# Two cross-attentions, quantised convolutional feed-forward and eight-expert mixture over four batches

A Trainium2 kernel in raw Bass, and a series of changes to it. Each change is traced through the code, then its result is given.

Each of four batches passes through attention with masks over 154 keys, a quantised feed-forward with a three-tap convolution, a second attention and a routed mixture of eight experts. The expert work of batch b - 1 is spread over turn b at named points: `EXPERT_STEPS` gives each point its share of 32 hidden and 32 output steps, and `EXPERT_ADDS` names the point where the vector engine adds each expert to `y_sum`. The tensor engine writes products into eight PSUM banks, the scalar engine applies the table functions, the vector engine does norms, maxima and sums, and the pool engine shares the elementwise work. Each engine runs its own in-order stream, and absolute semaphore counts from `Signal.at(b, k)` order the engines against each other and the vector engine against itself.

## The inputs

The reference program's inputs, by name, type and shape:

~~~text
x: float32 [4, 512, 128]
ctx_1024: float32 [4, 154, 128]
mask_BxSxS2_bk1: bool [4, 512, 154]
L0_ffn_w1: float32 [512, 128]
L0_ffn_conv_w: float32 [512, 1, 3]
L0_ffn_conv_b: float32 [512]
L0_ffn_w2: float32 [128, 512]
L1_xattn_Wq: float32 [128, 128]
L1_xattn_bq: float32 [128]
L1_xattn_Wk: float32 [128, 128]
L1_xattn_bk: float32 [128]
L1_xattn_Wv: float32 [128, 128]
L1_xattn_bv: float32 [128]
L1_xattn_Wo: float32 [128, 128]
L1_xattn_bo: float32 [128]
L1_ffn_centroids: float32 [8, 128]
L1_ffn_Wp: float32 [128, 128]
L1_ffn_bp: float32 [128]
L1_ffn_W1: float32 [8, 128, 512]
L1_ffn_b1: float32 [8, 512]
L1_ffn_W2: float32 [8, 512, 128]
L1_ffn_b2: float32 [8, 128]
~~~

## The kernel

This version passes the check below. Parts that the changes do not touch are left out, as marked.

~~~python
from contextlib import ExitStack
import numpy as np
import concourse.bass as bass
from concourse import mybir
F32 = mybir.dt.float32
F16 = mybir.dt.float16
U8 = mybir.dt.uint8
U32 = mybir.dt.uint32
ALU = mybir.AluOpType
ACT = mybir.ActivationFunctionType
AX_X = mybir.AxisListType.X
P = 128
BATCH, SEQ, D = 4, 512, 128
KEYS = 154
HEADS, HD = 16, 8
GROUPS, PER_GROUP = 4, 4
TILES = SEQ // P
REST = KEYS - P
QUAD = 32
HIDDEN = 512
CH = HIDDEN // P
EXPERTS = 8
ROUND = 12582912.0
W1_SCALE = 256.0
MASKED = -10000.0
LN_EPS = 1e-5
RING = 16
PAIRS = (CH + 1) * GROUPS // 2
I32 = mybir.dt.int32
RSQRT_GUESS = 1597463007
NEWTON = 3
LN_STEPS = 3 + 3 * NEWTON
CENTROID_STEPS = 7 + 3 * NEWTON
DISTANCE_STEPS = 18 + 2 + 3 * NEWTON
RANK_STEPS = DISTANCE_STEPS + 2 + 3 * NEWTON + 2 + 2 * TILES
ROUTE_STEPS = RANK_STEPS + 10
MAX_HEADS = ((0, 3), (3, 3), (6, 3), (9, 3), (12, 2), (14, 2))
EXPERT_STEPS = {"max0_0": (1, 0), "max0_1": (1, 0), "max0_3": (1, 0), "max0_4": (1, 0), "max0_6": (1, 0),
                "max0_7": (0, 1), "max0_9": (0, 1), "shift0": (0, 1), "bias": (0, 1), "quant": (5, 4), "conv": (6, 5),
                "hq": (3, 3), "norm2": (4, 2), "query1": (2, 2), "max1_0": (1, 0), "max1_1": (1, 1), "max1_3": (1, 0),
                "max1_4": (0, 1), "max1_5": (0, 1), "max1_6": (1, 0), "max1_7": (0, 1), "max1_9": (1, 0),
                "exp1": (0, 4), "out1": (1, 0), "copied1": (1, 0), "norm3": (0, 4)}
HIDDEN_STEPS, OUTPUT_STEPS = {}, {}
for _kind, _steps in enumerate((HIDDEN_STEPS, OUTPUT_STEPS)):
    _at = 0
    for _name, _n in EXPERT_STEPS.items():
        _steps[_name] = range(_at, _at + _n[_kind])
        _at += _n[_kind]
    assert _at == EXPERTS * (CH, TILES)[_kind]
EXPERT_ADDS = {name: range(e, e + 1) for e, name in
               enumerate(("quant", "steps", "conv", "hq", "query1", "shift1", "exp1", "norm3"))}
LATE = 3
class Signal:
    def __init__(self, sem, per, first=0):
        self.sem, self.per, self.first = sem, per, first
    def at(self, b, k):
        return b * self.per + (k + self.first)
def build(nc, x, ctxt, ctx_km, mask_tm, mask_t, w1t, conv_w, conv_b, w2t, wq_t, bq, wk_t, bk_col, wv_t, kv_bias_in,
          wo_t, bo, cent, wp, wpt, bp, bp_col, moe_w1, moe_b1, moe_w2, moe_b2, ident_in, blocks_in, iota_in, out):
    with ExitStack() as ctx:
        def sb(name, shape, dt=F32):
            return ctx.enter_context(nc.sbuf_tensor(name, shape, dt))
        def sem(name):
            return ctx.enter_context(nc.semaphore(name))
        def sig(name, per, first=0):
            return Signal(sem(name), per, first)
        ident = sb("ident", [P, P])
        ident16 = sb("ident16", [P, P], F16)
        mask_diag = sb("mask_diag", [P, P], F16)
        ones = sb("ones", [P, P])
        head_blocks = sb("head_blocks", [P, HEADS])
        iota8 = sb("iota8", [P, EXPERTS])
        bit_w1 = sb("bit_w1", [P, HIDDEN], F16)
        bit_w2 = sb("bit_w2", [P, CH, D], F16)
# ... lines 75 to 156 left out
        h_whole = o_t
        hq = sb("hq", [P, TILES, HIDDEN], F16)
        hq_t = sb("hq_t", [P, TILES, CH, P], F16)
        x_hi = sb("x_hi", [P, SEQ], F16)
# ... lines 161 to 175 left out
        ps = ctx.enter_context(nc.psum_tensor("ps", [P, 8 * 512], F32))
        def bank(i, n=1):
            return ps[:, 512 * i:512 * (i + n)]
        def bank16(i):
            return bank(i).bitcast(F16)
        s_const = sem("s_const_loaded")
        s_bit_w = sem("s_bitnet_weights_loaded")
        s_proj_w = sem("s_projection_weights_loaded")
        s_kv_w = sem("s_key_value_weights_loaded")
        s_exp_w1 = sem("s_expert_w1_loaded")
# ... lines 186 to 242 left out
        tanh = sig("tanh", CH)
        silu = sig("silu_twice", CH)
        h_tr = sig("h_transposed", CH)
        hq_scale = sig("hq_scale", 6)
# ... lines 247 to 274 left out
        def wait(eng, signal, b, k):
            eng.wait_ge(signal.sem, signal.at(b, k))
        block = ctx.enter_context(nc.Block())
        @block.sync
        def _(sp):
# ... lines 280 to 290 left out
            sp.dma_start(cb[:], conv_b).then_inc(s_bit_w, 16)
            sp.wait_ge(s_proj_w, 16 * 10)
            sp.dma_start(ew1_raw.rearrange("p (e f) -> p e f", e=EXPERTS), moe_w1.rearrange("e d f -> d e f")).then_inc(s_exp_w1, 16)
            sp.dma_start(ew2[:], moe_w2.rearrange("e (c p) d -> p e c d", p=P)).then_inc(s_exp_rest, 16)
# ... lines 295 to 310 left out
        def _(pool):
            for n, t in enumerate([*k_main, *k_rest]):
                nc.gpsimd.memset(t[:].rearrange("p a b -> p (a b)").bitcast(F32), 0.0).then_inc(s_pool_set, 1)
            pool.wait_ge(s_const, 32)
            pool.wait_ge(s_memset, 7)
            def square(m):
# ... lines 317 to 341 left out
                if experts:
                    square(b - 1)
                blocks(1, k1_t[:])
                features(1, kv1[:, :, 0:D])
                wait(pool, x2_out, b, TILES)
                nc.gpsimd.tensor_tensor(x2_bo[:], x2[:], bo_s[:].unsqueeze(1).broadcast_to([P, TILES, D]),
                                        ALU.add).then_inc(x2b_out.sem, 1)
            turn(0, False)
            with pool.Fori(1, BATCH) as b:
                turn(b, True)
            square(BATCH - 1)
        @block.scalar
        def _(act):
            act.dma_start(head_blocks[:], blocks_in).then_inc(s_const, 16)
            act.dma_start(ident[:], ident_in).then_inc(s_const, 16)
            act.dma_start(wkv_s[:, 0:D], wk_t).then_inc(s_kv_w, 16)
            act.dma_start(wkv_s[:, D:2 * D], wv_t).then_inc(s_kv_w, 16)
            act.dma_start(bk_s[:], bk_col).then_inc(s_kv_w, 16)
            act.dma_start(kv_bias[:], kv_bias_in).then_inc(s_kv_w, 16)
            act.dma_start(iota8[:], iota_in).then_inc(s_proj_w, 16)
            act.dma_start(wq_s[:], wq_t).then_inc(s_proj_w, 16)
            act.dma_start(bq_s[:], bq.partition_broadcast(P)).then_inc(s_proj_w, 16)
            act.dma_start(wo_s[:], wo_t).then_inc(s_proj_w, 16)
            act.dma_start(bo_s[:], bo.partition_broadcast(P)).then_inc(s_proj_w, 16)
            act.dma_start(wp_c[:, 0:D], wp).then_inc(s_proj_w, 16)
            act.dma_start(wp_t, wpt).then_inc(s_proj_w, 16)
            act.dma_start(zc_bias[:, 0:D], bp.partition_broadcast(P)).then_inc(s_proj_w, 16)
            act.dma_start(bp_s[:], bp_col).then_inc(s_proj_w, 16)
            act.dma_start(cent_s[:], cent).then_inc(s_proj_w, 16)
            def normalised_transposed(m):
                wait(act, xn2_tr, m, 1)
                nc.scalar.activation(xn_t[:], bank(3), ACT.Copy).then_inc(xn2_out.sem, 1)
                nc.scalar.activation(x_hi[:], bank(3), ACT.Copy).then_inc(xn2_out.sem, 1)
            def weights_by_expert(m):
                wait(act, comb_tr, m, 1)
                nc.scalar.activation(comb_t[:], bank(4)[0:EXPERTS, :], ACT.Copy).then_inc(combt_out.sem, 1)
            def gelus(m, steps):
                for n in steps:
                    e, c = divmod(n, CH)
                    wait(act, h_mm, m, n + 1)
                    if e >= 2:
                        wait(act, y_mm, m, e - 1)
                    nc.scalar.activation(hidden[:, e % 2, c], bank(5), ACT.Gelu, bias=eb1[:, n:n + 1],
                                         scale=1.0 / W1_SCALE).then_inc(gelu.sem, 1)
            def bring_table(function):
                nc.scalar.activation(table[:], ones[:, 0:1], function)
            def k_operands(b, l):
# ... lines 389 to 392 left out
                for j in range(PER_GROUP):
                    quad = slice(QUAD * j, QUAD * (j + 1))
                    nc.scalar.activation(k_main[l][quad, j::PER_GROUP, :], src[quad, 0],
                                         ACT.Copy).then_inc(k_ready[l].sem, 1)
                    nc.scalar.activation(k_rest[l][quad, :, quad], src[quad, 1, :, quad],
                                         ACT.Copy).then_inc(k_ready[l].sem, 1)
            def values(b, l, src):
                v_by_head = src.rearrange("p c (h d) -> p c h d", d=HD)
                nc.scalar.activation(v_main[l][:, :, 0:HD], v_by_head[:, 0], ACT.Copy).then_inc(v_ready[l].sem, 1)
                for j in range(PER_GROUP):
                    quad = slice(QUAD * j, QUAD * (j + 1))
                    nc.scalar.activation(v_rest[l][quad, j::PER_GROUP, 0:HD], v_by_head[quad, 1, j::PER_GROUP],
                                         ACT.Copy).then_inc(v_ready[l].sem, 1)
            def q_transposed(b, l):
                wait(act, qh_t[l], b, 1)
                nc.scalar.activation(q_hi_t[:], bank16(2 if l == 0 else 4)[:, 0:SEQ],
                                     ACT.Copy).then_inc(qh_out[l].sem, 1)
            def first_operands(b):
# ... lines 411 to 414 left out
                nc.scalar.activation(k1_t[:], bank(1)[:, 0:KEYS], ACT.Identity,
                                     bias=bk_s[:, 0:1]).then_inc(k1t_out.sem, 1)
                values(b, 0, ctx_k[:])
            def turn(b, experts, last=False):
                def experts_at(point, part=slice(None)):
                    if experts:
                        gelus(b - 1, HIDDEN_STEPS.get(point, range(0))[part])
                def attention(l):
                    wait(act, q_split[l], b, 1)
                    for part in (slice(0, HD), slice(2 * HD, 3 * HD)):
                        nc.scalar.activation(q_feat[:, :, :, part], q_hi[:].rearrange("p t (h d) -> p t h d", d=HD),
                                             ACT.Copy).then_inc(q_hi2[l].sem, 1)
                    def q_operand(t):
                        wait(act, qf_t[l], b, t + 1)
                        nc.scalar.activation(q_op[:, :, t * P:(t + 1) * P],
                                             bank16(4)[:, 0:SEQ].rearrange("p (g k) -> p g k", g=GROUPS),
                                             ACT.Copy).then_inc(q_out[l].sem, 1)
                    for t in range(TILES):
                        for p in range(3):
                            experts_at(f"max{l}_{3 * t + p}")
                            if p == 1 and t >= 1:
                                q_operand(t - 1)
                    bring_table(ACT.Exp)
                    q_operand(TILES - 1)
                    for k in range(PAIRS):
                        wait(act, s_key[l], b, k + 1)
                        if 2 * k + 1 >= RING:
                            wait(act, pv[l], b, (2 * k + 1 - RING) // 5 + 1)
                        slot = 2 * k % RING
                        nc.scalar.activation(probs[:, slot:slot + 2, :],
                                             bank(2 * (k % 2), 2).rearrange("p (c t) -> p c t", c=2),
                                             ACT.Exp).then_inc(exped[l].sem, 1)
                    if experts:
                        bring_table(ACT.Gelu)
                if experts:
                    bring_table(ACT.Gelu)
                    normalised_transposed(b - 1)
                attention(0)
                if experts:
                    weights_by_expert(b - 1)
                else:
                    act.wait_ge(s_exp_w1, 16)
                    nc.scalar.activation(ew1_hi[:].rearrange("p e f -> p (e f)"), ew1_raw, ACT.Copy,
                                         scale=W1_SCALE).then_inc(s_ew1, 1)
                experts_at("quant")
                wait(act, xq_tr, b, 1)
                nc.scalar.activation(xq_t[:], bank16(0)[:, 0:SEQ], ACT.Copy).then_inc(xqt_out.sem, 1)
                wait(act, step_mm, b, 1)
                nc.scalar.activation(step_row[:], bank(4), ACT.Copy).then_inc(step_out.sem, 1)
                experts_at("conv", slice(0, 1))
                for c in range(CH):
                    wait(act, h_scaled, b, c + 1)
                    nc.scalar.activation(h_conv[:, c], h_pad[:, c, 0:SEQ], ACT.Identity, bias=cb[:, c:c + 1],
                                         scale=cw[:, c, 0:1]).then_inc(tap0.sem, 1)
                    if c in (1, 3):
                        experts_at("conv", slice(1 + c // 2, 2 + c // 2))
                for c in range(CH):
                    experts_at("conv", slice(3 + c, 4 + c))
                    wait(act, taps, b, 2 * c + 2)
                    nc.scalar.activation(h_tanh[:, c], h_conv[:, c], ACT.Tanh, scale=0.5).then_inc(tanh.sem, 1)
                k_operands(b, 1)
                experts_at("hq")
                for t in range(TILES):
                    wait(act, hq_whole, b, t + 1)
                    nc.scalar.activation(hq[:, t], h_whole[:, t], ACT.Identity,
                                         bias=minus_round[:, 0:1]).then_inc(hq_out.sem, 1)
                for t in range(TILES):
                    wait(act, hq_tr, b, t + 1)
                    nc.scalar.activation(hq_t[:, t].rearrange("p c k -> p (c k)"), bank16(4)[:, 0:HIDDEN],
                                         ACT.Copy).then_inc(hqt_out.sem, 1)
                experts_at("norm2")
                wait(act, kv_out, b, 1)
                values(b, 1, kv1[:, :, D:2 * D])
                wait(act, xn1_tr, b, 1)
                nc.scalar.activation(xn_t[:], bank(4), ACT.Copy).then_inc(xn1_out.sem, 1)
                experts_at("query1")
                q_transposed(b, 1)
                attention(1)
                experts_at("out1")
                wait(act, a_tr, b, 1)
                nc.scalar.activation(attn_t[:], bank(4), ACT.Copy).then_inc(at_out.sem, 1)
                experts_at("copied1")
                if not last:
                    first_operands(b + 1)
            act.wait_ge(s_memset, 7)
            first_operands(0)
            turn(0, False)
            with act.Fori(1, BATCH - 1) as b:
                turn(b, True)
            turn(BATCH - 1, True, last=True)
            normalised_transposed(BATCH - 1)
            gelus(BATCH - 1, range(CH * LATE))
            weights_by_expert(BATCH - 1)
            gelus(BATCH - 1, range(CH * LATE, CH * EXPERTS))
        @block.vector
        def _(dve):
# ... lines 511 to 519 left out
                nc.vector.memset(k_feat[l][:].rearrange("p c h f -> p (c h f)").bitcast(F32), 0.0).then_inc(s_wabs, 1)
                nc.vector.memset(v_main[l][:], 0.0).then_inc(s_wabs, 1)
                nc.vector.memset(v_rest[l][:], 0.0).then_inc(s_wabs, 1)
            nc.vector.memset(q_feat[:].rearrange("p t h f -> p (t h f)").bitcast(F32), 0.0).then_inc(s_wabs, 1)
            nc.vector.memset(ones[:], 1.0).then_inc(s_wabs, 1)
            nc.vector.memset(h_pad[:, :, 0:SEQ + 2:SEQ + 1], 0.0).then_inc(s_wabs, 1)
            dve.wait_ge(s_wabs, 9)
            for l in range(2):
                shift_part = slice(3 * HD, 3 * HD + 2)
                nc.vector.memset(k_feat[l][:, 0, :, shift_part], 1.0).then_inc(s_wabs, 1)
                nc.vector.memset(v_main[l][:, :, HD:HD + 1], 1.0).then_inc(s_wabs, 1)
                for j in range(PER_GROUP):
                    rows = slice(QUAD * j, QUAD * j + REST)
                    nc.vector.memset(k_feat[l][rows, 1, :, shift_part], 1.0).then_inc(s_wabs, 1)
                    nc.vector.memset(v_rest[l][rows, j::PER_GROUP, HD:HD + 1], 1.0).then_inc(s_wabs, 1)
            dve.wait_ge(s_wabs, 29)
            for n in range(7):
                nc.vector.memset(top[:], 0.0).then_inc(s_memset, 1)
                dve.wait_ge(s_memset, n + 1)
            dve.wait_ge(s_const, 32)
            nc.vector.tensor_copy(ident16[:], ident[:]).then_inc(s_ident, 1)
            nc.vector.tensor_scalar(mask_diag[:], ident[:], MASKED, None, ALU.mult).then_inc(s_ident, 1)
            nc.vector.memset(minus_round[:], -ROUND).then_inc(s_ident, 1)
            def sum_bitnet_weights():
                dve.wait_ge(s_bit_w, 64)
                nc.vector.tensor_reduce(abs_sums[:, 0:1], w1_raw, AX_X, ALU.add,
                                        apply_absolute_value=True).then_inc(s_bit, 1)
                nc.vector.tensor_reduce(abs_sums[:, 1:2], w2_raw, AX_X, ALU.add,
                                        apply_absolute_value=True).then_inc(s_bit, 1)
            def make_bitnet_weights():
                dve.wait_ge(s_wsum, 1)
                nc.vector.tensor_scalar(w_mean[:], bank(7)[:, 0:2], 1.0 / (HIDDEN * D), 1e-5, ALU.mult,
                                        ALU.max).then_inc(s_bit, 1)
                dve.wait_ge(s_bit, 3)
                nc.vector.reciprocal(w_scale[:], w_mean[:]).then_inc(s_bit, 1)
                dve.wait_ge(s_bit, 4)
                nc.vector.reciprocal(w_step[:], w_scale[:]).then_inc(s_bit, 1)
                done = 5
                for n, (raw, bit) in enumerate(((w1_raw, bit_w1[:]), (w2_raw, bit_w2[:].rearrange("p c d -> p (c d)")))):
                    nc.vector.tensor_scalar(raw, raw, w_scale[:, n:n + 1], ROUND, ALU.mult, ALU.add).then_inc(s_bit, 1)
                    dve.wait_ge(s_bit, done + 1)
# ... lines 561 to 569 left out
            def project_centroids():
                dve.wait_ge(s_proj_w, 16 * 10)
                next_centroid_step(nc.vector.tensor_tensor(cent_sq, cent_s[:], cent_s[:], ALU.mult))
                next_centroid_step(nc.vector.tensor_reduce(cent_n[:, 0:1], cent_sq, AX_X, ALU.add))
# ... lines 574 to 656 left out
            def route_weights(m):
# ... lines 658 to 663 left out
                for n in range(2):
                    target = comb[:] if n == 0 else r8[:, 6]
                    then(nc.vector.tensor_tensor(target, all_tokens(iota8[:]), spread(best_f[:, :, n]),
                                                 ALU.is_equal))
                    then(nc.vector.tensor_tensor(target, target, spread(r1[:, 6 + n]), ALU.mult))
                then(nc.vector.tensor_tensor(comb[:], comb[:], r8[:, 6], ALU.add))
                assert step[0] == ROUTE_STEPS, step[0]
            def start_sum(m):
                wait(dve, b2_mm, m, 1)
                wait(dve, stored, m, 0)
                nc.vector.tensor_tensor(y_sum[:], bank(4).rearrange("p (t d) -> p t d", t=TILES), x3[:],
                                        ALU.add).then_inc(y_used.sem, 1)
# ... lines 676 to 683 left out
            def layernorm(b, n, src, dst, shrink=1.0, stats=True):
                if stats:
                    for t in range(TILES):
                        nc.vector.bn_stats(moments[:, t], src[:, t]).then_inc(ln_mom[n].sem, 1)
                wait(dve, ln_mom[n], b, TILES)
                nc.vector.memset(gate[:], 0.0)
                for t in range(TILES):
                    nc.vector.bn_aggr(mean_var[:, t], moments[:, t]).then_inc(ln_mom[n].sem, 1)
                wait(dve, ln_mom[n], b, 2 * TILES)
                count = [0]
                def then(instruction):
                    count[0] += 1
                    instruction.then_inc(ln_rstd[n].sem, 1)
                    wait(dve, ln_rstd[n], b, count[0])
                then(nc.vector.tensor_scalar(newton[:, 0], mean_var[:, :, 1], LN_EPS, shrink, ALU.add, ALU.mult))
                inverse_root(then, newton[:, 0], rstd[:], newton[:, 1])
                assert count[0] == LN_STEPS
                for t in range(TILES):
                    nc.vector.tensor_scalar(dst[:, t], src[:, t], mean_var[:, t, 0:1], rstd[:, t:t + 1],
                                            ALU.subtract, ALU.mult).then_inc(ln_out[n].sem, 1)
                wait(dve, ln_out[n], b, TILES)
# ... lines 705 to 710 left out
            def first_norm(b):
                wait(dve, x_loaded, b, 16)
                layernorm(b, 0, x_in, q_f, shrink=float(HD))
                split_q(b, 0)
# ... lines 715 to 723 left out
            def turn(b, experts, last=False):
                def experts_at(point):
                    if experts:
                        expert_adds(b - 1, EXPERT_ADDS[point])
                def attention(l, meanwhile):
                    for t in range(TILES):
                        for p in range(3):
                            m = 3 * t + p
                            (h0, n), _ = MAX_HEADS[2 * p], MAX_HEADS[2 * p + 1]
                            wait(dve, s_tok[l], b, m + 1)
                            scores = bank(2 * (m % 2), 2).rearrange("p (c x) -> p c x", c=2)[:, :, 0:n * KEYS]
                            nc.vector.tensor_reduce(neg_max[:, t, h0:h0 + 2 * n].rearrange("p (c h) -> p c h", c=2),
                                                    scores.rearrange("p c (h k) -> p c h k", k=KEYS), AX_X, ALU.max,
                                                    negate=True).then_inc(maxed[l].sem, 1)
                        wait(dve, maxed[l], b, 3 * t + 3)
                        nc.vector.tensor_copy(q_feat[:, t, :, 3 * HD], neg_max[:, t]).then_inc(shift[l].sem, 1)
                        wait(dve, shift[l], b, 2 * t + 1)
                        nc.vector.tensor_tensor(q_feat[:, t, :, 3 * HD + 1], neg_max[:, t], q_feat[:, t, :, 3 * HD],
                                                ALU.subtract).then_inc(shift[l].sem, 1)
                    for g in range(GROUPS):
                        for work in meanwhile[g]:
                            work()
                        wait(dve, pv[l], b, g + 1)
                        nc.vector.tensor_copy(o_t[:, g], bank(4 + g % 2)).then_inc(o_out[l].sem, 1)
                    wait(dve, o_tok[l], b, 1)
                    o = bank(0, 4).rearrange("p (s f) -> p s f", f=QUAD)
                    nc.vector.reciprocal(denom[:], o[:, :, HD]).then_inc(attn_out[l].sem, 1)
                    wait(dve, attn_out[l], b, 1)
                    nc.vector.tensor_tensor(attn[:].rearrange("p t (h d) -> p (t h) d", d=HD), o[:, :, 0:HD],
                                            denom[:].unsqueeze(2).broadcast_to([P, TILES * HEADS, HD]),
                                            ALU.mult).then_inc(attn_out[l].sem, 1)
                    wait(dve, attn_out[l], b, 2)
                if experts:
                    low_half(b - 1)
                    projection(b - 1)
                    attention(0, [[lambda: route_distances(b - 1)], [lambda: route_ranks(b - 1)],
                                  [lambda: route_weights(b - 1)], []])
                else:
                    attention(0, [[make_bitnet_weights], [project_centroids], [], []])
                nc.vector.tensor_tensor(x1[:], x_in[:], attn[:], ALU.add).then_inc(x1_out.sem, 1)
                wait(dve, x1_out, b, 1)
# ... lines 765 to 768 left out
                nc.vector.tensor_scalar(top[:], top[:], 1e-5, None, ALU.max).then_inc(xq_scale.sem, 1)
                wait(dve, xq_scale, b, 2)
                nc.vector.reciprocal(a_scale[:], top[:]).then_inc(xq_scale.sem, 1)
                wait(dve, xq_scale, b, 3)
                nc.vector.tensor_scalar(a_scale[:], a_scale[:], 127.0, None, ALU.mult).then_inc(xq_scale.sem, 1)
                wait(dve, xq_scale, b, 4)
                for t in range(TILES):
                    nc.vector.tensor_scalar(x_whole[:, t], xn[:, t], a_scale[:, t:t + 1], ROUND, ALU.mult,
                                            ALU.add).then_inc(xq_out.sem, 1)
                nc.vector.reciprocal(a_step[:], a_scale[:]).then_inc(xq_scale.sem, 1)
                wait(dve, xq_out, b, TILES)
                nc.vector.tensor_scalar(xq[:], x_whole[:], ROUND, None, ALU.subtract).then_inc(xq_out.sem, 1)
                wait(dve, xq_scale, b, 5)
                for t in range(TILES):
                    nc.vector.tensor_scalar(step_diag[:, t], ident[:], a_step[:, t:t + 1], w_step[:, 0:1], ALU.mult,
                                            ALU.mult).then_inc(diag_out.sem, 1)
                if experts:
                    start_sum(b - 1)
                experts_at("quant")
                experts_at("steps")
                wait(dve, step_out, b, 1)
                for c in range(CH):
                    wait(dve, up, b, c + 1)
                    nc.vector.tensor_tensor(h_pad[:, c, 1:SEQ + 1], bank(c), step_row[:],
                                            ALU.mult).then_inc(h_scaled.sem, 1)
                for c in range(CH):
                    wait(dve, tap0, b, c + 1)
                    for k in (1, 2):
                        if k == 2:
                            wait(dve, taps, b, 2 * c + 1)
                        else:
                            wait(dve, h_scaled, b, c + 1)
                        nc.vector.scalar_tensor_tensor(out=h_conv[:, c], in0=h_pad[:, c, k:SEQ + k],
                                                       scalar=cw[:, c, k:k + 1], in1=h_conv[:, c], op0=ALU.mult,
                                                       op1=ALU.add).then_inc(taps.sem, 1)
                experts_at("conv")
                for c in range(CH):
                    wait(dve, tanh, b, c + 1)
                    nc.vector.scalar_tensor_tensor(out=h_tanh[:, c], in0=h_tanh[:, c], scalar=1.0, in1=h_conv[:, c],
                                                   op0=ALU.add, op1=ALU.mult).then_inc(silu.sem, 1)
                wait(dve, h_tr, b, CH)
                nc.vector.tensor_reduce(top[:], bank(0, 4).rearrange("p (t f) -> p t f", t=TILES), AX_X, ALU.max,
                                        apply_absolute_value=True).then_inc(hq_scale.sem, 1)
                wait(dve, hq_scale, b, 1)
                nc.vector.tensor_scalar(top[:], top[:], 2e-5, None, ALU.max).then_inc(hq_scale.sem, 1)
                wait(dve, hq_scale, b, 2)
                nc.vector.reciprocal(a_scale[:], top[:]).then_inc(hq_scale.sem, 1)
                wait(dve, hq_scale, b, 3)
                nc.vector.tensor_scalar(a_scale[:], a_scale[:], 127.0, None, ALU.mult).then_inc(hq_scale.sem, 1)
                wait(dve, hq_scale, b, 4)
                for t in range(TILES):
                    nc.vector.tensor_scalar(h_whole[:, t], bank(t), a_scale[:, t:t + 1], ROUND, ALU.mult,
                                            ALU.add).then_inc(hq_whole.sem, 1)
                nc.vector.reciprocal(a_step[:], a_scale[:]).then_inc(hq_scale.sem, 1)
                wait(dve, hq_scale, b, 5)
                nc.vector.tensor_scalar(a_step[:], a_step[:], w_step[:, 1:2], 0.5, ALU.mult,
                                        ALU.mult).then_inc(hq_scale.sem, 1)
                wait(dve, hq_scale, b, 6)
                experts_at("hq")
                for t in range(TILES):
                    wait(dve, down, b, t + 1)
                    nc.vector.scalar_tensor_tensor(out=x2[:, t], in0=bank(t)[:, 0:D], scalar=a_step[:, t:t + 1],
                                                   in1=x1[:, t], op0=ALU.mult, op1=ALU.add).then_inc(x2_out.sem, 1)
                    wait(dve, x2_out, b, t + 1)
                    nc.vector.memset(gate[:], 0.0)
                    nc.vector.bn_stats(moments[:, t], x2[:, t]).then_inc(ln_mom[2].sem, 1)
                layernorm(b, 2, x2, xn, stats=False)
                if not experts:
                    dve.wait_ge(s_bq, 1)
                wait(dve, q_mm, b, 1)
                nc.vector.scalar_tensor_tensor(out=q_f[:], in0=bank(0).rearrange("p (t d) -> p t d", t=TILES),
                                               scalar=HD ** -0.5, in1=bq_s[:].unsqueeze(1).broadcast_to([P, TILES, D]),
                                               op0=ALU.mult, op1=ALU.add).then_inc(q_ready.sem, 1)
                wait(dve, q_ready, b, 1)
                split_q(b, 1)
                experts_at("query1")
                next_norm = [] if last else [lambda: first_norm(b + 1)]
                if experts:
                    attention(1, [[lambda: experts_at("shift1")], next_norm, [lambda: experts_at("exp1")], []])
                else:
                    attention(1, [[transpose_centroids, low_expert_weights], next_norm, [], []])
                wait(dve, o_mm, b, 1)
                wait(dve, x2b_out, b, 1)
                nc.vector.tensor_tensor(x3[:], bank(0).rearrange("p (t d) -> p t d", t=TILES), x2_bo[:],
                                        ALU.add).then_inc(x3_out.sem, 1)
                wait(dve, x3_out, b, 1)
                layernorm(b, 3, x3, xn)
                if not experts:
                    centroid_constants()
                if not last:
                    bias_keys_values(b + 1)
                experts_at("norm3")
            first_norm(0)
            sum_bitnet_weights()
            bias_keys_values(0)
            turn(0, False)
            with dve.Fori(1, BATCH - 1) as b:
                turn(b, True)
# ... lines 867 to 875 left out
        def _(pe):
            pe.wait_ge(s_memset, 7)
            pe.wait_ge(s_ident, 3)
            def transposed(dst, src):
                for t in range(TILES):
                    mm = nc.tensor.transpose(dst[:, t * P:(t + 1) * P], src[:, t],
                                             ident[:] if dst.dtype == F32 else ident16[:])
                return mm
# ... lines 884 to 907 left out
            def hidden_step(m, n):
# ... lines 909 to 914 left out
                e, c = divmod(n, CH)
                w = slice(c * P, (c + 1) * P)
                nc.tensor.matmul(bank(5), ew1_hi[:, e, w], x_hi[:], start=True, stop=False)
                nc.tensor.matmul(bank(5), ew1_hi[:, e, w], x_lo[:], start=False, stop=False)
# ... lines 919 to 963 left out
            def turn(b, experts, last=False):
                def experts_at(point):
                    if experts:
                        expert_steps(b - 1, HIDDEN_STEPS.get(point, ()), OUTPUT_STEPS.get(point, ()))
# ... lines 968 to 979 left out
                def weighted_values(l, g):
# ... lines 981 to 985 left out
                    for c in range(2):
                        for j in range(PER_GROUP):
                            quad = slice(QUAD * j, QUAD * (j + 1))
                            n = 5 * g + (j if c == 0 else 4)
                            mm = nc.tensor.matmul(bank(4 + g % 2)[quad, :], (v_rest if c else v_main)[l][:, 4 * g + j, :],
# ... lines 991 to 993 left out
                def attention(l):
# ... lines 995 to 998 left out
                    def feature_transposes(t):
                        wait(pe, shift[l], b, 2 * t + 2)
                        if t == 0:
                            wait(pe, k_ready[l], b, 2 * PER_GROUP)
                            wait(pe, q_hi2[l], b, 2)
                            wait(pe, q_split[l], b, 2)
                        if t >= 1:
                            wait(pe, q_out[l], b, t)
                        for g in range(GROUPS):
                            mm = nc.tensor.transpose(bank16(4)[:, g * P:(g + 1) * P],
                                                     q_feat[:, t, 4 * g:4 * g + 4, :].rearrange("p h f -> p (h f)"),
                                                     ident16[:])
                        mm.then_inc(qf_t[l].sem, 1)
# ... lines 1012 to 1017 left out
                                h0, n = MAX_HEADS[2 * p + s]
                                dst = bank(2 * (m % 2) + s)[:, 0:n * KEYS]
                                mm = nc.tensor.matmul(dst, q_hi_t[:, t * P:(t + 1) * P],
                                                      k_blocks[l][:, h0:h0 + n, :].rearrange("p h k -> p (h k)"),
                                                      start=True, stop=(l == 1))
                                if l == 0:
                                    mm = nc.tensor.matmul(dst.rearrange("p (h k) -> p h k", k=KEYS), mask_diag[:],
                                                          m_tok[:, t].unsqueeze(1).broadcast_to([P, n, KEYS]),
                                                          start=False, stop=True)
                            mm.then_inc(s_tok[l].sem, 1)
                            if m == 0 and l == 0 and experts:
                                projection(b - 1, b)
                            experts_at(f"max{l}_{m}")
                            if m == 0 and l == 0 and experts:
                                wait(pe, z_out, b - 1, 1)
                            if p == 1 and t >= 1:
                                feature_transposes(t - 1)
                    experts_at(f"shift{l}")
                    feature_transposes(TILES - 1)
                    wait(pe, q_out[l], b, TILES)
                    wait(pe, k_ready[l], b, 2 * PER_GROUP)
                    if l == 0:
                        wait(pe, masks, b, 2)
                    k = 0
                    for g, ahead in enumerate((5, 8, 10, 10)):
                        while k < ahead:
                            score_pair(l, k)
                            k += 1
                        weighted_values(l, g)
                        if l == 1 and g == 1:
                            experts_at("exp1")
                    for g in range(GROUPS):
                        wait(pe, o_out[l], b, g + 1)
                        for t in range(TILES):
                            mm = nc.tensor.transpose(bank(t)[:, g * P:(g + 1) * P], o_t[:, g, t * P:(t + 1) * P],
                                                     ident[:])
                    mm.then_inc(o_tok[l].sem, 1)
                if experts:
                    norm_transposes(b - 1)
# ... lines 1057 to 1061 left out
                wait(pe, k1t_out, b, 1)
                attention(0)
                if experts:
                    bias_products(b - 1, lambda: experts_at("bias"))
                else:
                    pe.wait_ge(s_cent, CENTROID_STEPS)
                    nc.tensor.transpose(bank(6)[:, 0:EXPERTS], cent_s[:],
                                        ident[0:EXPERTS, 0:EXPERTS]).then_inc(s_cent_pe, 1)
                experts_at("quant")
                if experts:
                    wait(pe, y_used, b - 1, 1)
# ... lines 1073 to 1082 left out
                key_features(b, 1)
                experts_at("conv")
                wait(pe, h_scaled, b, CH)
                for c in range(CH):
                    wait(pe, silu, b, c + 1)
                    for t in range(TILES):
                        mm = nc.tensor.transpose(bank(t)[:, c * P:(c + 1) * P], h_tanh[:, c, t * P:(t + 1) * P],
                                                 ident[:])
                    mm.then_inc(h_tr.sem, 1)
                experts_at("hq")
                wait(pe, k_ready[1], b, 2 * PER_GROUP)
                def down_product(t):
                    for c in range(CH):
                        mm = nc.tensor.matmul(bank(t)[:, 0:D], hq_t[:, t, c], bit_w2[:, c], start=(c == 0),
                                              stop=(c == CH - 1))
                    mm.then_inc(down.sem, 1)
                for t in range(TILES):
                    wait(pe, hq_out, b, t + 1)
                    if t >= 1:
                        wait(pe, hqt_out, b, t)
                    for c in range(CH):
                        mm = nc.tensor.transpose(bank16(4)[:, c * P:(c + 1) * P], hq[:, t, c * P:(c + 1) * P],
                                                 ident16[:])
                    mm.then_inc(hq_tr.sem, 1)
                    if t >= 1:
                        down_product(t - 1)
                wait(pe, hqt_out, b, TILES)
                down_product(TILES - 1)
                experts_at("norm2")
                wait(pe, ln_out[2], b, TILES)
                transposed(bank(4), xn).then_inc(xn1_tr.sem, 1)
                wait(pe, xn1_out, b, 1)
                if not experts:
                    pe.wait_ge(s_proj_w, 16 * 10)
                for t in range(TILES):
                    mm = nc.tensor.matmul(bank(0)[:, t * D:(t + 1) * D], xn_t[:, t * P:(t + 1) * P], wq_s[:],
                                          start=True, stop=True)
                mm.then_inc(q_mm.sem, 1)
                experts_at("query1")
                q_transposes(b, 1)
                attention(1)
                experts_at("out1")
                wait(pe, attn_out[1], b, 2)
                transposed(bank(4), attn).then_inc(a_tr.sem, 1)
                experts_at("copied1")
                wait(pe, at_out, b, 1)
                for t in range(TILES):
                    mm = nc.tensor.matmul(bank(0)[:, t * D:(t + 1) * D], attn_t[:, t * P:(t + 1) * P], wo_s[:],
                                          start=True, stop=True)
                mm.then_inc(o_mm.sem, 1)
                if not experts:
# ... lines 1134 to 1139 left out
                if not last:
                    first_products(b + 1, True)
                experts_at("norm3")
            pe.wait_ge(s_kv_w, 16 * 4)
            first_products(0, False)
# ... lines 1145 to 1152 left out
            expert_steps(BATCH - 1, range(CH, late), range(late - CH))
            bias_products(BATCH - 1, lambda: None)
            expert_steps(BATCH - 1, range(late, CH * EXPERTS), range(late - CH, CH * (EXPERTS - 1)))
            expert_steps(BATCH - 1, range(0), range(CH * (EXPERTS - 1), CH * EXPERTS))
def kernel(x, ctx_1024, mask_BxSxS2_bk1, L0_ffn_w1, L0_ffn_conv_w, L0_ffn_conv_b, L0_ffn_w2, L1_xattn_Wq, L1_xattn_bq,
# ... lines 1158 to 1173 left out
    arrays = {
# ... lines 1175 to 1194 left out
        "iota_in": np.tile(np.arange(EXPERTS, dtype=np.float32), (P, 1)),
# ... lines 1196 to 1198 left out
    args = [nc.dram_tensor(n, a.shape, mybir.dt.from_np(a.dtype), kind="ExternalInput").ap()
            for n, a in arrays.items()]
    out = nc.dram_tensor("out_dram", (BATCH, SEQ, D), F32, kind="ExternalOutput").ap()
# ... lines 1202 to 1205 left out
~~~

## The check

Each version is built for the chip and then run in the instruction-level simulator with its race detector on. The run must end, and the outputs must be finite and agree with the reference within bounds. A version can fail by a data race (a PSUM bank conflict among them), a semaphore race, a deadlock, NaN or inf, wrong values, a read of memory that it has not written, or a refusal by the build. The simulator fills memory that was never written with NaN and refuses most reads of bytes that still belong to an earlier tile.

## Change 1, to the kernel above

~~~diff
--- before.py
+++ after.py
@@ -48,7 +48,7 @@
         _at += _n[_kind]
     assert _at == EXPERTS * (CH, TILES)[_kind]
 EXPERT_ADDS = {name: range(e, e + 1) for e, name in
-               enumerate(("quant", "steps", "conv", "hq", "query1", "shift1", "exp1", "norm3"))}
+               enumerate(("quant", "steps", "conv", "hq", "norm2", "shift1", "exp1", "norm3"))}
 LATE = 3
 class Signal:
     def __init__(self, sem, per, first=0):
@@ -833,6 +833,7 @@
                     nc.vector.memset(gate[:], 0.0)
                     nc.vector.bn_stats(moments[:, t], x2[:, t]).then_inc(ln_mom[2].sem, 1)
                 layernorm(b, 2, x2, xn, stats=False)
+                experts_at("norm2")
                 if not experts:
                     dve.wait_ge(s_bq, 1)
                 wait(dve, q_mm, b, 1)
@@ -841,7 +842,6 @@
                                                op0=ALU.mult, op1=ALU.add).then_inc(q_ready.sem, 1)
                 wait(dve, q_ready, b, 1)
                 split_q(b, 1)
-                experts_at("query1")
                 next_norm = [] if last else [lambda: first_norm(b + 1)]
                 if experts:
                     attention(1, [[lambda: experts_at("shift1")], next_norm, [lambda: experts_at("exp1")], []])
~~~

The change moves the vector engine's add of expert 4 from the `query1` point, after `split_q`, to a `norm2` point before the wait on `q_mm`. Two things are to be checked: whether the tensor engine can finish expert 4's output steps, the last at `query1`, without `q_ready` or `split_q`, and whether every expert is still added once, in order, in each turn with experts.

Expert 4 owns output steps 16 to 19: `norm2` holds 16 and 17, `query1` holds 18 and 19. After `norm2` the tensor engine waits for `ln_out[2]`, which `layernorm(b, 2, x2, xn, stats=False)` has completed before the moved add. It then transposes `xn`, waits for the scalar engine's `xn1_out`, issues the `q_mm` products and reaches `experts_at("query1")`. Only afterwards does `q_transposes(b, 1)` stand.

The scalar engine copies `xn_t` and runs gelus 23 and 24 before `q_transposed(b, 1)`. Gelu 24 belongs to expert 6 and waits for `y_mm` to cover expert 4, that is step 19, which reads gelus 16 to 19 and not 24. So nothing on the way to step 19 needs `q_ready` or `split_q`, and the vector engine's add completes before its wait on `q_mm`.

The vector engine's calls now run `quant`, `steps`, `conv`, `hq`, `norm2`, `shift1`, `exp1`, `norm3`. These are exactly the eight keys of `EXPERT_ADDS`, mapped to experts 0 to 7, and the `query1` call went with its key. Each turn with experts adds the eight experts once each, in ascending order.

Verdict: it passes the check.

Result: the version passed the check.

## Change 2, on top of change 1

~~~diff
--- before.py
+++ after.py
@@ -36,10 +36,10 @@
 ROUTE_STEPS = RANK_STEPS + 10
 MAX_HEADS = ((0, 3), (3, 3), (6, 3), (9, 3), (12, 2), (14, 2))
 EXPERT_STEPS = {"max0_0": (1, 0), "max0_1": (1, 0), "max0_3": (1, 0), "max0_4": (1, 0), "max0_6": (1, 0),
-                "max0_7": (0, 1), "max0_9": (0, 1), "shift0": (0, 1), "bias": (0, 1), "quant": (5, 4), "conv": (6, 5),
-                "hq": (3, 3), "norm2": (4, 2), "query1": (2, 2), "max1_0": (1, 0), "max1_1": (1, 1), "max1_3": (1, 0),
+                "max0_7": (0, 1), "max0_9": (0, 1), "shift0": (0, 1), "bias": (0, 1), "quant": (5, 3), "conv": (6, 5),
+                "hq": (3, 3), "norm2": (4, 3), "query1": (2, 2), "max1_0": (1, 0), "max1_1": (1, 1), "max1_3": (1, 0),
                 "max1_4": (0, 1), "max1_5": (0, 1), "max1_6": (1, 0), "max1_7": (0, 1), "max1_9": (1, 0),
-                "exp1": (0, 4), "out1": (1, 0), "copied1": (1, 0), "norm3": (0, 4)}
+                "exp1": (0, 3), "out1": (1, 1), "copied1": (1, 0), "norm3": (0, 4)}
 HIDDEN_STEPS, OUTPUT_STEPS = {}, {}
 for _kind, _steps in enumerate((HIDDEN_STEPS, OUTPUT_STEPS)):
     _at = 0
~~~

The change moves one output step from `quant` to `norm2` and one from `exp1` to `out1`, shifting the step numbers between them. Two things are to be checked: whether expert 1's add at `steps` can complete with its last output step at `conv`, and whether expert 6's add at `exp1` can complete with its last output step at `out1`, behind the tensor engine's waits on `o_out`.

Output steps 4–6 now stand at `quant` and 7–11 at `conv`, so expert 1's last step, 7, comes at `conv`. The vector engine blocks at `steps` before writing `h_pad`. The tensor engine reaches `experts_at("conv")` ahead of `wait(pe, h_scaled, b, CH)`, so step 7 is issued and this add completes. Step 15 moves to `norm2`, after the down products, which need nothing the vector engine does past its `hq` add, so expert 3 completes too.

Expert 6 owns steps 24–27. `exp1` now holds 24–26 and `out1` holds 27. On the vector engine `experts_at("exp1")` is the work of `meanwhile[2]`, ahead of group 2's `tensor_copy` into `o_t`. By then groups 0 and 1 have incremented `o_out[1]`, two of this turn's four.

Those two copies free `bank(4)` and `bank(5)` for groups 2 and 3, so the tensor engine enters the transposes and stops at `wait(pe, o_out[l], b, g + 1)` with g = 2. The third increment lies behind expert 6's add, the add needs step 27, and step 27 lies behind `attention(1)` on the tensor engine. The circle is closed.

Verdict: it deadlocks.

Result: the version deadlocked.

~~~text
DeadlockException: Deadlock detected!
simulate(): machine quiescent with 21 timeline(s) still parked — deadlock:
  Core 0: PE waits for DVE, DVE waits for PE.
  The program has branches, so an instruction said to be still to come may never run.
  Core 0: PE is stuck at I-4631 (Matmult, kernel.py:1052): weighted_values_copied1 (Sem174) is 6 and must be >= 7. DVE I-2332 (TensorCopy, kernel.py:747) adds 1 on each pass of its loop, and DVE is stuck in that loop at I-2427;
~~~

## Change 3, to the kernel above

~~~diff
--- before.py
+++ after.py
@@ -358,7 +358,7 @@
             act.dma_start(wkv_s[:, D:2 * D], wv_t).then_inc(s_kv_w, 16)
             act.dma_start(bk_s[:], bk_col).then_inc(s_kv_w, 16)
             act.dma_start(kv_bias[:], kv_bias_in).then_inc(s_kv_w, 16)
-            act.dma_start(iota8[:], iota_in).then_inc(s_proj_w, 16)
+            act.dma_start(iota8[:], iota_in).then_inc(s_const, 16)
             act.dma_start(wq_s[:], wq_t).then_inc(s_proj_w, 16)
             act.dma_start(bq_s[:], bq.partition_broadcast(P)).then_inc(s_proj_w, 16)
             act.dma_start(wo_s[:], wo_t).then_inc(s_proj_w, 16)
@@ -536,7 +536,7 @@
             for n in range(7):
                 nc.vector.memset(top[:], 0.0).then_inc(s_memset, 1)
                 dve.wait_ge(s_memset, n + 1)
-            dve.wait_ge(s_const, 32)
+            dve.wait_ge(s_const, 48)
             nc.vector.tensor_copy(ident16[:], ident[:]).then_inc(s_ident, 1)
             nc.vector.tensor_scalar(mask_diag[:], ident[:], MASKED, None, ALU.mult).then_inc(s_ident, 1)
             nc.vector.memset(minus_round[:], -ROUND).then_inc(s_ident, 1)
~~~

The change makes the `iota8` load increment `s_const` instead of `s_proj_w` and raises the vector engine's wait on `s_const` from 32 to 48. Two things are to be checked: whether the pool engine's wait for 32 on `s_const` guarantees that the constants it reads have landed, and whether the loads that increment `s_proj_w` reach the `16 * 10` that its waiters require.

Three loads now increment `s_const` by 16 each, `head_blocks`, `ident` and `iota8`, all started by the scalar engine. The pool engine still runs `pool.wait_ge(s_const, 32)`, and no line makes the scalar engine hold the `iota8` load until that wait has passed. The Trainium skill's DMA page says that a load's 16 increments come from up to 16 engines that finish independently, and that completion is not first-in first-out per issuing engine.

A count of 32 can therefore be 16 from `iota8` and 16 from one of the other loads, or any such mixture. The pool's wait no longer proves that `head_blocks` and `ident` have landed, on the chip as in the simulator: a semaphore race on `s_const`. The vector engine's wait for 48 counts all three and is sound.

For `s_proj_w`, ten printed loads made 160. Without `iota8` nine remain, 144, and waiters such as `dve.wait_ge(s_proj_w, 16 * 10)` would starve. That second fault shows only once every engine has parked, while the race appears when the early `iota8` load increments `s_const`, so the race is met first.

Verdict: it fails with a semaphore race.

Result: the version failed with a semaphore race.

~~~text
SemaphoreRace: Activation (I-196) increments semaphore 100:s_const_loaded from 32 to 48 and is not ordered after Pool (I-127)'s wait for it >= 32, which can be met by Activation (I-190) (incremented it to 16), Activation (I-191) (incremented it to 32) and also by Activation (I-191) (incremented it to 32) and this update: on hardware the wait may pass after either.
~~~
